# A change to a kernel

A Trainium2 kernel in Tile for eight cores. Each change is traced through the code before it is run; then its result is given, and at the end why.

## The inputs

From the reference program:

~~~python
kernel_name = 'mk_audio_tower_d2_tok_audfeat512_r4_1dc763'
~~~

The reference program's inputs, by name, type and shape, before any split over the cores:

~~~text
x: bfloat16 [64, 256, 64]
L0_tok_weight: bfloat16 [128, 192]
L0_tok_bias: bfloat16 [1, 128]
L0_attn_W_v: bfloat16 [128, 128]
L0_attn_W_theta: bfloat16 [128, 128]
L0_ffn_Wq: bfloat16 [1024, 128]
L0_ffn_bq: bfloat16 [1024]
L0_ffn_keys: bfloat16 [8, 2, 128, 64]
L0_ffn_w_down_embed: bfloat16 [16384, 128]
L0_ffn_w_up_embed: bfloat16 [16384, 128]
L1_attn_Wq: bfloat16 [128, 512]
L1_attn_Wk: bfloat16 [128, 512]
L1_attn_Wv: bfloat16 [128, 512]
L1_attn_Wo: bfloat16 [512, 128]
L1_attn_bo: bfloat16 [128]
L1_ffn_attn_w: bfloat16 [128, 1]
L1_ffn_attn_b: bfloat16 [1]
L1_ffn_gate_w: bfloat16 [128, 8]
L1_ffn_gate_b: bfloat16 [8]
L1_ffn_w1: bfloat16 [8, 128, 512]
L1_ffn_b1: bfloat16 [8, 512]
L1_ffn_w2: bfloat16 [8, 512, 128]
L1_ffn_b2: bfloat16 [8, 128]
~~~

## The kernel

This version passes the check below.

~~~python
import numpy as np
import ml_dtypes
import concourse.bass as bass
import concourse.tile as tile
from concourse import mybir
BF = mybir.dt.bfloat16
F32 = mybir.dt.float32
I32 = mybir.dt.int32
U32 = mybir.dt.uint32
ALU = mybir.AluOpType
ACTF = mybir.ActivationFunctionType
AX = mybir.AxisListType
PSUM = bass.MemoryType.PSUM
DRAM = bass.MemoryType.DRAM
B, S, D = 8, 85, 128
N = B * S
HALF = 4 * S
def input_shard_spec():
    return {"x": (("core_a", "core_b", "hbm"), None, None)}
class K:
    def __init__(self, tc, ins, outs):
        self.tc, self.nc, self.ins, self.outs = tc, tc.nc, ins, outs
    def const(self, arr, dt, name):
        nc = self.nc
        t = self.wp.tile(list(arr.shape), dt, name=name)
        src = nc.inline_tensor(arr, name="c_" + name)
        nc.scalar.dma_start(out=t[:], in_=src[tuple(slice(None) for _ in arr.shape)])
        return t
    def pin(self):
        self.nc.scalar.preload_act_table_set("natural_log_exp_and_others")
    def bankpair(self):
        return self.psX.tile([128, 2, 512], F32, name="px2")
    def bank(self, dt=F32):
        return self.psM.tile([128, 512 if dt == F32 else 1024], dt, name="pm")
    def bankc(self, dt=F32):
        return self.psC.tile([128, 512 if dt == F32 else 1024], dt, name="pc")
    def layernorm(self, h, out, lo, hi):
        nc = self.nc
        n = hi - lo
        hb = self.lp.tile([128, HALF], BF, name="ln_hb")
        nc.scalar.copy(hb[:, 0:n], h[:, lo:hi])
        ps = self.bankpair()
        mp, vp = ps[:, 0, 0:n], ps[:, 1, 0:n]
        nc.tensor.matmul(mp, self.onesd[:], hb[:, 0:n], start=True, stop=True)
        xc = self.lp.tile([128, HALF], F32, name="ln_xc")
        nc.vector.tensor_tensor(out=xc[:, 0:n], in0=h[:, lo:hi], in1=mp, op=ALU.subtract)
        yield
        nc.scalar.activation(out=hb[:, 0:n], in_=xc[:, 0:n], func=ACTF.Square)
        nc.tensor.matmul(vp, self.onesd[:], hb[:, 0:n], start=True, stop=True)
        rs = self.lp.tile([128, HALF], F32, name="ln_rs")
        yield
        nc.scalar.activation(out=rs[:, 0:n], in_=vp, func=ACTF.Ln, bias=self.eps[:])
        nc.scalar.activation(out=rs[:, 0:n], in_=rs[:, 0:n], func=ACTF.Exp, scale=-0.5)
        nc.vector.tensor_tensor(out=out[:, lo:hi], in0=xc[:, 0:n], in1=rs[:, 0:n], op=ALU.mult)
    def run(self):
        tc, nc, ins = self.tc, self.nc, self.ins
        from contextlib import ExitStack
        with ExitStack() as es:
            P = lambda **k: es.enter_context(tc.tile_pool(**k))
            T = dict(reuse_waits="tile")
            self.wp = P(name="w", bufs=1)
            self.psX = P(name="psX", bufs=2, space=PSUM)
            self.psM = P(name="psM", bufs=2, space=PSUM)
            self.psC = P(name="psC", bufs=2, space=PSUM)
            self.dp = P(name="dram", bufs=1, space=DRAM)
            self.lp = P(name="lnp", bufs=2, **T)
            self.ip = P(name="gidx", bufs=1, **T)
            self.gp = P(name="g", bufs=4, **T)
            self.gt2 = P(name="g2", bufs=2, **T)
            with ExitStack() as ds:
                D = lambda **k: ds.enter_context(tc.tile_pool(**k))
                self.pw = D(name="pw", bufs=1, **T)
                self.sp = D(name="ps", bufs=2, **T)
                with (tc.tile_pool(name="fw", bufs=1, **T) as self.fw, tc.tile_pool(name="fs", bufs=2, **T) as self.fs,
                      tc.tile_pool(name="wdn", bufs=4, **T) as self.wdp, tc.tile_pool(name="il", bufs=3, **T) as self.ilp):
                    self.setup()
                    self.front_weights()
                    for _ in zip(self.front(0), self.front(1)):
                        pass
                    self.peer_weights()
                    self.build_tables()
                self.gxp = D(name="gx", bufs=2, **T)
                self.op = D(name="oh", bufs=2, **T)
                self.dense()
            with tc.tile_pool(name="bw", bufs=1, **T) as self.bw, tc.tile_pool(name="bs", bufs=2, **T) as self.sp:
                self.load_back()
                with tc.manual_schedule(engines={mybir.EngineType.PE, mybir.EngineType.Activation, mybir.EngineType.DVE}):
                    for b0, b1 in GROUPS:
                        self.drive(self.back(b0, b1))
    def drive(self, gen):
        for cost in gen:
            self.clock += cost
            if cost:
                self.step()
    def step(self):
        live = []
        for c in self.live:
            if next(c, None) is not None:
                live.append(c)
        self.live = live
        if self.gchunks and self.gpos <= self.clock:
            self.start_chunk()
    def start_chunk(self):
        c = self.gather_chunk(*self.gchunks.pop(0))
        next(c)
        self.live.append(c)
        self.gpos += 7.8
    def flush(self, n):
        while self.gchunks and self.gchunks[0][0] < n:
            self.clock = max(self.clock, self.gpos)
            self.step()
        while self.live:
            self.step()
    def setup(self):
        tc, nc, ins, wp = self.tc, self.nc, self.ins, self.wp
        bf = ml_dtypes.bfloat16
        self.pin()
        self.xt = [self.fw.tile([S, 4, 192], BF, name="xt%d" % k) for k in range(2)]
        for k in (1, 0):
            nc.sync.dma_start(out=self.xt[k][:], in_=ins["x"][4 * k:4 * k + 4, 0:255, :].rearrange("b (n t) d -> n b (t d)", t=3))
        self.tw = self.fw.tile([128, 192], BF, name="tw")
        nc.scalar.dma_start(out=self.tw[:], in_=ins["L0_tok_weight"][:, :])
        self.identb = self.const(np.eye(128).astype(bf), BF, "identb")
        self.wv0 = self.fw.tile([128, 2, 128], BF, name="wv0")
        nc.scalar.dma_start(out=self.wv0[:, 0, :], in_=ins["L0_attn_W_theta"][:, :])
        nc.scalar.dma_start(out=self.wv0[:, 1, :], in_=ins["L0_attn_W_v"][:, :])
        self.tb = self.fw.tile([1, 128], BF, name="tb")
        nc.scalar.dma_start(out=self.tb[:], in_=ins["L0_tok_bias"][:, :])
        self.onesd = wp.tile([128, 128], BF, name="onesd")
        nc.vector.memset(self.onesd[:], 1.0 / 128)
        self.ones = wp.tile([128, HALF], BF, name="ones")
        nc.vector.memset(self.ones[:], 1.0)
        self.eps = wp.tile([128, 1], F32, name="eps")
        nc.vector.memset(self.eps[:], 1e-5)
        self.keys = self.fw.tile([128, 16, 64], BF, name="keys")
        nc.sync.dma_start(out=self.keys[:], in_=ins["L0_ffn_keys"].rearrange("h c e f -> e (h c) f"))
        self.pwq = self.fw.tile([128, 8, 128], BF, name="pwq")
        nc.sync.dma_start(out=self.pwq[:], in_=ins["L0_ffn_Wq"].rearrange("(h p) d -> p h d", p=128))
        self.pbq = self.fw.tile([8, 128], BF, name="pbq")
        nc.scalar.dma_start(out=self.pbq[:], in_=ins["L0_ffn_bq"].rearrange("(h p) -> h p", p=128))
        self.codes = wp.tile([128, 128], I32, name="codes")
        nc.gpsimd.iota(self.codes[:], [[1, 128]], base=0, channel_multiplier=0)
        self.identf = self.const(np.eye(128).astype(np.float32), F32, "identf")
        self.wdn, self.wu = [], self.pw.tile([128, 128, 128], BF, name="wu")
        wd = ins["L0_ffn_w_down_embed"].rearrange("(i j) d -> i j d", j=128)
        wu = ins["L0_ffn_w_up_embed"].rearrange("(i j) d -> i j d", j=128)
        for c in range(8):
            js = slice(c * 16, c * 16 + 16)
            nc.sync.dma_start(out=self.wu[:, js, :], in_=wu[:, js, :])
            t = self.wdp.tile([128, 16, 128], BF, name="wdn")
            nc.sync.dma_start(out=t[:], in_=wd[:, js, :])
            self.wdn.append(t)
        self.table = self.dp.tile([16384, 256], BF, name="table")
        self.iota = self.pw.tile([128, 128, CP], BF, name="iota")
        nc.gpsimd.iota(self.iota[:], [[1, 128], [0, CP]], base=0, channel_multiplier=0, allow_small_or_imprecise_dtypes=True)
    def load_back(self):
        nc, ins, wp = self.nc, self.ins, self.bw
        bf = ml_dtypes.bfloat16
        def row(name, n, src):
            t = wp.tile([1, n], BF, name=name)
            nc.sync.dma_start(out=t[:], in_=src)
            return t
        one = lambda ap: ap.rearrange("(a b) -> a b", a=1)
        self.aw = []
        for k in "qkv":
            t = wp.tile([128, 512], BF, name="aw" + k)
            nc.sync.dma_start(out=t[:], in_=ins["L1_attn_W" + k][:, :])
            self.aw.append(t)
        self.awo = wp.tile([128, 4, 128], BF, name="awo")
        nc.sync.dma_start(out=self.awo[:], in_=ins["L1_attn_Wo"].rearrange("(c p) o -> p c o", p=128))
        self.wp, keep = wp, self.wp
        self.mask = self.const(np.triu(np.ones((S, S))).astype(bf), BF, "mask")
        bo = np.zeros((128, 2))
        bo[0:64, 0] = 1
        bo[64:128, 1] = 1
        self.bones = self.const(bo.astype(bf), BF, "bones")
        self.wp = keep
        self.abo = row("abo", 128, one(ins["L1_attn_bo"]))
        self.faw = row("faw", 128, ins["L1_ffn_attn_w"].rearrange("d a -> a d"))
        self.fab = row("fab", 1, one(ins["L1_ffn_attn_b"]))
        self.fgb = row("fgb", 8, one(ins["L1_ffn_gate_b"]))
        self.fgw = wp.tile([128, 8], BF, name="fgw")
        nc.sync.dma_start(out=self.fgw[:], in_=ins["L1_ffn_gate_w"][:, :])
        bb = wp.tile([40, 128], BF, name="bb")
        nc.sync.dma_start(out=bb[0:32, :], in_=ins["L1_ffn_b1"].rearrange("e (c p) -> (e c) p", p=128))
        nc.sync.dma_start(out=bb[32:40, :], in_=ins["L1_ffn_b2"][:, :])
        self.w1 = wp.tile([128, 8, 512], BF, name="w1")
        nc.sync.dma_start(out=self.w1[:], in_=ins["L1_ffn_w1"].rearrange("e d h -> d e h"))
        self.w2 = wp.tile([128, 32, 128], BF, name="w2")
        nc.sync.dma_start(out=self.w2[:], in_=ins["L1_ffn_w2"].rearrange("e (c p) o -> p (e c) o", p=128))
        pt = self.bank(BF)
        nc.tensor.transpose(pt[:, 0:40], bb[:], self.identb[0:40, 0:40])
        self.b12 = wp.tile([128, 40], F32, name="b12")
        nc.vector.tensor_copy(out=self.b12[:], in_=pt[:, 0:40])
        pa = self.bank()
        nc.tensor.matmul(pa[:, 0:128], self.faw[:], self.ones[0:1, 0:128], start=True, stop=True)
        self.awb = wp.tile([128, 128], BF, name="awb")
        nc.vector.tensor_copy(out=self.awb[:], in_=pa[:, 0:128])
        self.fabr = wp.tile([1, 128], BF, name="fabr")
        nc.vector.tensor_copy(out=self.fabr[:], in_=self.fab[:].to_broadcast([1, 128]))
        nc.tensor.matmul(pa[:, 128:136], self.ones[0:1, 0:128], self.fgb[:], start=True, stop=True)
        self.gbb = wp.tile([128, 8], F32, name="gbb")
        nc.vector.tensor_copy(out=self.gbb[:], in_=pa[:, 128:136])
        self.xn1 = wp.tile([128, N], BF, name="xn1")
        self.xn2 = wp.tile([128, N], BF, name="xn2")
        self.gates = wp.tile([128, 8, 8], F32, name="gates")
    def front_weights(self):
        nc = self.nc
        self.wt1 = self.fw.tile([128, 128], BF, name="wt1")
        self.wt2 = self.fw.tile([64, 128], BF, name="wt2")
        self.wtv = self.fw.tile([128, 256], BF, name="wtv")
        pt = self.bank(BF)
        nc.tensor.transpose(pt[:, 0:128], self.tw[:, 0:128], self.identb[:])
        nc.tensor.transpose(pt[0:64, 128:256], self.tw[:, 128:192], self.identb[:])
        nc.tensor.transpose(pt[:, 256:384], self.wv0[:, 0, :], self.identb[:])
        nc.tensor.transpose(pt[:, 384:512], self.wv0[:, 1, :], self.identb[:])
        nc.vector.tensor_copy(out=self.wt1[:], in_=pt[:, 0:128])
        nc.vector.tensor_copy(out=self.wt2[:], in_=pt[0:64, 128:256])
        nc.scalar.copy(self.wtv[:], pt[:, 256:512])
        self.h = self.wp.tile([128, N], F32, name="h")
        self.q = self.wp.tile([128, N], BF, name="q")
        self.xn0 = self.fw.tile([128, N], BF, name="xn0")
        self.onesS = self.fw.tile([S, S], BF, name="onesS")
        nc.vector.memset(self.onesS[:], 1.0 / S)
    def front(self, hf):
        nc, sp = self.nc, self.fs
        h, q, xn = self.h, self.q, self.xn0
        lo, hi = hf * HALF, hf * HALF + HALF
        p1, p2 = self.bank(BF), self.bankc(BF)
        for j in range(4):
            nc.tensor.transpose(p1[:, j * 86:j * 86 + S], self.xt[hf][:, j, 0:128], self.identb[0:S, 0:S])
            nc.tensor.transpose(p2[0:64, j * 86:j * 86 + S], self.xt[hf][:, j, 128:192], self.identb[0:S, 0:S])
        yield
        s1 = sp.tile([128, 4, S], BF, name="s1")
        s2 = sp.tile([64, 4, S], BF, name="s2")
        nc.vector.tensor_copy(out=s1[:], in_=p1[:, 0:344].rearrange("p (b n) -> p b n", b=4)[:, :, 0:S])
        nc.scalar.copy(s2[:], p2[0:64, 0:344].rearrange("p (b n) -> p b n", b=4)[:, :, 0:S])
        ph = self.bank()
        nc.tensor.matmul(ph[:, 0:HALF], self.wt1[:], s1[:].rearrange("p b n -> p (b n)"), start=True, stop=False)
        nc.tensor.matmul(ph[:, 0:HALF], self.wt2[:], s2[:].rearrange("p b n -> p (b n)"), start=False, stop=False)
        nc.tensor.matmul(ph[:, 0:HALF], self.tb[:], self.ones[0:1, 0:HALF], start=False, stop=True)
        nc.vector.tensor_copy(out=h[:, lo:hi], in_=ph[:, 0:HALF])
        yield
        for _ in self.layernorm(h, xn, lo, hi):
            yield
        tv = sp.tile([S, 4, 256], BF, name="tv")
        pv = self.bankpair()
        for j in range(4):
            b = hf * 4 + j
            nc.tensor.matmul(pv[0:S, j // 2, (j % 2) * 256:(j % 2) * 256 + 256], xn[:, b * S:b * S + S], self.wtv[:], start=True, stop=True)
        nc.scalar.copy(tv[:, 0:2, :], pv[0:S, 0, :].rearrange("p (a b) -> p a b", a=2))
        nc.vector.tensor_copy(out=tv[:, 2:4, :], in_=pv[0:S, 1, :].rearrange("p (a b) -> p a b", a=2))
        yield
        pk = self.bank()
        for j in range(4):
            nc.tensor.matmul(pk[:, j * 128:j * 128 + 128], tv[:, j, 0:128], tv[:, j, 128:256], start=True, stop=True)
        kv = sp.tile([128, 4, 128], BF, name="kv")
        nc.scalar.mul(kv[:], pk[:].rearrange("p (a b) -> p a b", a=4), 1.0 / (S * float(np.sqrt(128.0))))
        po = self.bankc()
        for j in range(4):
            b = hf * 4 + j
            o = po[:, j * S:j * S + S]
            nc.tensor.matmul(o, tv[:, j, 128:256], self.onesS[:], start=True, stop=False)
            nc.tensor.matmul(o, kv[:, j, :], xn[:, b * S:b * S + S], start=False, stop=True)
        nc.vector.tensor_tensor(out=h[:, lo:hi], in0=h[:, lo:hi], in1=po[:, 0:HALF], op=ALU.add)
        yield
        for _ in self.layernorm(h, q, lo, hi):
            yield
        yield
    def peer_weights(self):
        nc, wp = self.nc, self.wp
        kt = self.fw.tile([128, 8, 128], BF, name="kt")
        pt = self.bankc(BF)
        for hh in range(8):
            nc.tensor.transpose(pt[:, hh * 128:(hh + 1) * 128], self.keys[:, 2 * hh:2 * hh + 2, :].rearrange("e c f -> e (c f)"), self.identb[:])
        nc.vector.tensor_copy(out=kt[:], in_=pt[:].rearrange("p (a b) -> p a b", a=8))
        pb = self.bank(BF)
        nc.tensor.transpose(pb[:, 0:8], self.pbq[:], self.identb[0:8, 0:8])
        bq = self.fw.tile([128, 8], BF, name="bqT")
        nc.vector.tensor_copy(out=bq[:], in_=pb[:, 0:8])
        M = self.pw.tile([128, 8, 2, 128], BF, name="M")
        bias = self.pw.tile([1, 8, 2, 128], BF, name="bias")
        for g in range(2):
            pm = self.bankpair()
            for j in range(4):
                hh = g * 4 + j
                for c in range(2):
                    pr = slice(c * 64, c * 64 + 64)
                    nc.tensor.matmul(pm[:, c, j * 128:(j + 1) * 128], self.pwq[pr, hh, :], kt[pr, hh, :], start=True, stop=True)
            src = pm[:].rearrange("p c (a b) -> p a c b", a=4)
            nc.scalar.copy(M[:, g * 4:g * 4 + 4, 0, :], src[:, :, 0, :])
            nc.vector.tensor_copy(out=M[:, g * 4:g * 4 + 4, 1, :], in_=src[:, :, 1, :])
        for g in range(2):
            pm = self.bankpair()
            for j in range(4):
                hh = g * 4 + j
                for c in range(2):
                    pr = slice(c * 64, c * 64 + 64)
                    nc.tensor.matmul(pm[0:1, c, j * 128:(j + 1) * 128], bq[pr, hh:hh + 1], kt[pr, hh, :], start=True, stop=True)
            nc.scalar.copy(bias[:, g * 4:g * 4 + 4, :, :], pm[0:1].rearrange("p c (a b) -> p a c b", a=4))
        self.M, self.bias = M, bias
    def build_tables(self):
        nc = self.nc
        tv = self.table[:, :].rearrange("(i j) (s d) -> i j s d", j=128, s=2)
        self.wdT = self.pw.tile([128, 128, 128], BF, name="wdT")
        for c in range(8):
            js = slice(c * 16, c * 16 + 16)
            il = self.ilp.tile([128, 16, 2, 128], BF, name="il")
            nc.vector.tensor_copy(out=il[:, :, 0, :], in_=self.wdn[c][:])
            nc.vector.tensor_copy(out=il[:, :, 1, :], in_=self.wu[:, js, :])
            nc.gpsimd.dma_start(out=tv[:, js, :, :], in_=il[:])
            for k in range(2):
                pt = self.bankc(BF)
                for j in range(8):
                    nc.tensor.transpose(pt[:, j * 128:(j + 1) * 128], self.wdn[c][:, k * 8 + j, :], self.identb[:])
                dst = self.wdT[:, c * 16 + k * 8:c * 16 + k * 8 + 8, :]
                nc.scalar.copy(dst, pt[:].rearrange("p (a b) -> p a b", b=128))
    def route(self, n0, T, ex):
        nc, sp = self.nc, self.sp
        Mf = self.M[:].rearrange("d h c e -> d (h c e)")
        bf = self.bias[:].rearrange("d h c e -> d (h c e)")
        v = sp.tile([128, 8, 2, 8], F32, name="v16")
        for j in range(4):
            ps = self.bank()
            nc.tensor.matmul(ps[0:T, :], self.q[:, n0:n0 + T], Mf[:, j * 512:(j + 1) * 512], start=True, stop=False)
            nc.tensor.matmul(ps[0:T, :], self.ones[0:1, 0:T], bf[:, j * 512:(j + 1) * 512], start=False, stop=True)
            sc = sp.tile([128, 4, 128], I32, name="sc")
            nc.vector.scalar_tensor_tensor(out=sc[0:T], in0=ps[0:T, :].bitcast(I32).rearrange("p (a b) -> p a b", a=4), scalar=-128, in1=self.codes[0:T].unsqueeze(1).to_broadcast([T, 4, 128]), op0=ALU.bitwise_and, op1=ALU.bitwise_or)
            for g in range(4):
                nc.vector.max(out=v[0:T, j * 2 + g // 2, g % 2, :], in_=sc[0:T, g, :].bitcast(F32))
        c1 = sp.tile([128, 8, 8], I32, name="c1")
        c2 = sp.tile([128, 8, 8], I32, name="c2")
        nc.vector.tensor_scalar(out=c1[0:T], in0=v[0:T, :, 0, :].bitcast(I32), scalar1=127, scalar2=7, op0=ALU.bitwise_and, op1=ALU.logical_shift_left)
        nc.vector.tensor_scalar(out=c2[0:T], in0=v[0:T, :, 1, :].bitcast(I32), scalar1=127, scalar2=None, op0=ALU.bitwise_and)
        sm = sp.tile([128, 8, 20], F32, name="sm")
        cc = sp.tile([128, 8, 20], I32, name="cc")
        for (a0, na, nb, o) in ((0, 1, 8, 0), (1, 1, 4, 8), (2, 2, 2, 12), (4, 4, 1, 16)):
            shp = [T, 8, na, nb]
            def bc(ap_a, ap_b):
                return ap_a.unsqueeze(3).to_broadcast(shp), ap_b.unsqueeze(2).to_broadcast(shp)
            if na == 1:
                A = lambda t: t.to_broadcast([T, 8, nb])
                sa, sb = v[0:T, :, 0, a0:a0 + 1].to_broadcast([T, 8, nb]), v[0:T, :, 1, 0:nb]
                ca, cb = c1[0:T, :, a0:a0 + 1].to_broadcast([T, 8, nb]), c2[0:T, :, 0:nb]
                so, co = sm[0:T, :, o:o + nb], cc[0:T, :, o:o + nb]
            elif nb == 1:
                sa, sb = v[0:T, :, 0, a0:a0 + na], v[0:T, :, 1, 0:1].to_broadcast([T, 8, na])
                ca, cb = c1[0:T, :, a0:a0 + na], c2[0:T, :, 0:1].to_broadcast([T, 8, na])
                so, co = sm[0:T, :, o:o + na], cc[0:T, :, o:o + na]
            else:
                sa, sb = bc(v[0:T, :, 0, a0:a0 + na], v[0:T, :, 1, 0:nb])
                ca, cb = bc(c1[0:T, :, a0:a0 + na], c2[0:T, :, 0:nb])
                so = sm[0:T, :, o:o + 4].rearrange("p h (a b) -> p h a b", a=na)
                co = cc[0:T, :, o:o + 4].rearrange("p h (a b) -> p h a b", a=na)
            nc.vector.tensor_tensor(out=so, in0=sa, in1=sb, op=ALU.add)
            nc.vector.tensor_tensor(out=co, in0=ca, in1=cb, op=ALU.bitwise_or)
        nc.vector.scalar_tensor_tensor(out=sm[0:T].bitcast(I32), in0=sm[0:T].bitcast(I32), scalar=-16384, in1=cc[0:T], op0=ALU.bitwise_and, op1=ALU.bitwise_or)
        top = sp.tile([128, 8, 8], F32, name="top")
        for hh in range(8):
            nc.vector.max(out=top[0:T, hh, :], in_=sm[0:T, hh, :])
        code = self.ip.tile([128, 8, 8], I32, name="code%d" % n0)
        nc.vector.tensor_scalar(out=code[0:T], in0=top[0:T].bitcast(I32), scalar1=16383, scalar2=None, op0=ALU.bitwise_and)
        nc.vector.tensor_scalar(out=top[0:T].bitcast(I32), in0=top[0:T].bitcast(I32), scalar1=-16384, scalar2=8192, op0=ALU.bitwise_and, op1=ALU.bitwise_or)
        nc.vector.tensor_tensor(out=ex[0:T], in0=top[0:T], in1=top[0:T, :, 0:1].to_broadcast([T, 8, 8]), op=ALU.subtract)
        return code
    def soft(self, name):
        nc = self.nc
        ex = self.ip.tile([128, 3, 8, 8], F32, name="ex" + name)
        nc.gpsimd.memset(ex[:], 0.0)
        return ex
    def softmax(self, ex):
        nc = self.nc
        nc.scalar.activation(out=ex[:], in_=ex[:], func=ACTF.Exp)
        es = self.sp.tile([128, 3, 8], F32, name="es")
        nc.vector.tensor_reduce(out=es[:], in_=ex[:], axis=AX.X, op=ALU.add)
        nc.vector.reciprocal(out=es[:], in_=es[:])
        wt = self.sp.tile([128, 3, 64], BF, name="wt")
        nc.vector.tensor_tensor(out=wt[:].rearrange("p r (h k) -> p r h k", h=8), in0=ex[:], in1=es[:].unsqueeze(3).to_broadcast([128, 3, 8, 8]), op=ALU.mult)
        return wt
    def gather_idx(self, n0, T, code):
        nc, sp = self.nc, self.sp
        P = T // 2
        cw = sp.tile([128, 64], F32, name="cw")
        nc.vector.tensor_copy(out=cw[0:T, :].rearrange("p (h k) -> p h k", h=8), in_=code[0:T])
        pt = self.bank()
        nc.tensor.transpose(pt[0:64, 0:T], cw[0:T, :], self.identf[0:T, 0:T])
        idx = self.ip.tile([128, 64], U32, name="idx%d" % n0)
        pv = pt[0:64, 0:T].rearrange("p (a t) -> p a t", t=2)
        for t in range(2):
            nc.vector.tensor_copy(out=idx[t * 64:t * 64 + 64, 0:P], in_=pv[:, :, t])
        return idx
    def gather_wm(self, n0, T, wt, idx):
        nc, sp = self.nc, self.sp
        P = T // 2
        wm = self.ip.tile([128, 64, 2], BF, name="wm%d" % n0)
        nc.vector.memset(wm[:], 0.0)
        pt = self.bank(BF)
        nc.tensor.transpose(pt[0:64, 0:T], wt[0:T, :], self.identb[0:T, 0:T])
        pv = pt[0:64, 0:T].rearrange("p (a t) -> p a t", t=2)
        for t in range(2):
            nc.vector.tensor_copy(out=wm[t * 64:t * 64 + 64, 0:P, t], in_=pv[:, :, t])
        return [(n0 + 2 * c0, min(CH, P - c0), idx, wm, c0) for c0 in range(0, P, CH)]
    def gather_chunk(self, n0, n, idx, wm, c0):
        nc = self.nc
        g = self.gp.tile([128, CH, 256], BF, name="g")
        for j in range(n):
            nc.gpsimd.indirect_dma_start(out=g[:, j, :], out_offset=None, in_=self.table[:, :], in_offset=bass.IndirectOffsetOnAxis(ap=idx[:, c0 + j:c0 + j + 1], axis=0))
        pg = self.bankc(BF)
        for j in range(n):
            nc.tensor.transpose(pg[:, j * 128:(j + 1) * 128], g[:, j, 0:128], self.identb[:])
        gt = self.gt2.tile([128, CH, 128], BF, name="gt")
        nc.scalar.copy(gt[:, 0:n, :], pg[:, 0:n * 128].rearrange("p (a b) -> p a b", b=128))
        yield 1
        pxo = self.bank()
        px, po = pxo[:, 0:2 * n], pxo[:, 32:32 + 2 * n]
        for j in range(n):
            nc.tensor.matmul(px[:, 2 * j:2 * j + 2], gt[:, j, :], self.q[:, n0 + 2 * j:n0 + 2 * j + 2], start=True, stop=True)
        ge = self.gt2.tile([128, 2 * CH], BF, name="ge")
        if self.in_back:
            x = self.gt2.tile([128, 2 * CH], F32, name="gex")
            u = self.gt2.tile([128, 2 * CH], F32, name="geu")
            x, u = x[:, 0:2 * n], u[:, 0:2 * n]
            nc.vector.tensor_copy(out=x, in_=px)
            nc.vector.tensor_tensor(out=u, in0=x, in1=x, op=ALU.mult)
            nc.vector.tensor_scalar(out=u, in0=u, scalar1=0.044715, scalar2=1.0, op0=ALU.mult, op1=ALU.add)
            nc.vector.tensor_tensor(out=u, in0=u, in1=x, op=ALU.mult)
            nc.scalar.activation(out=u, in_=u, func=ACTF.Exp, scale=-2.0 * float(np.sqrt(2.0 / np.pi)))
            nc.vector.tensor_scalar(out=u, in0=u, scalar1=1.0, scalar2=None, op0=ALU.add)
            nc.vector.reciprocal(out=u, in_=u)
            nc.vector.tensor_tensor(out=ge[:, 0:2 * n], in0=u, in1=x, op=ALU.mult)
        else:
            nc.scalar.activation(out=ge[:, 0:2 * n], in_=px, func=ACTF.Gelu_apprx_tanh)
        V = self.gt2.tile([128, 2 * CH], BF, name="V")
        nc.vector.tensor_tensor(out=V[:, 0:2 * n], in0=ge[:, 0:2 * n], in1=wm[:, c0:c0 + n, :].rearrange("p a t -> p (a t)"), op=ALU.mult)
        yield 1
        for j in range(n):
            nc.tensor.matmul(po[:, 2 * j:2 * j + 2], g[:, j, 128:256], V[:, 2 * j:2 * j + 2], start=True, stop=True)
        hv = self.h[:, n0:n0 + 2 * n]
        nc.vector.tensor_tensor(out=hv, in0=hv, in1=po, op=ALU.add)
    def dense_ij(self, n0, T, code):
        nc, sp = self.nc, self.sp
        P = T // 2
        ij = sp.tile([128, 2, 64], I32, name="ij")
        cf = code[0:T].rearrange("p h k -> p (h k)")
        nc.vector.tensor_scalar(out=ij[0:T, 0, :], in0=cf, scalar1=7, scalar2=None, op0=ALU.logical_shift_right)
        nc.vector.tensor_scalar(out=ij[0:T, 1, :], in0=cf, scalar1=127, scalar2=None, op0=ALU.bitwise_and)
        cw = sp.tile([128, 2, 64], BF, name="cwb")
        nc.vector.tensor_copy(out=cw[0:T], in_=ij[0:T])
        pt = self.bank(BF)
        nc.tensor.transpose(pt[:, 0:T], cw[0:T].rearrange("p a b -> p (a b)"), self.identb[0:T, 0:T])
        ijw = self.ip.tile([128, 3, 64], BF, name="ijw%d" % n0)
        for k in range(2):
            pv = pt[k * 64:k * 64 + 64, 0:T].rearrange("p (a t) -> p a t", t=2)
            for t in range(2):
                nc.vector.tensor_copy(out=ijw[t * 64:t * 64 + 64, k, 0:P], in_=pv[:, :, t])
        return ijw
    def dense_w(self, T, wt, ijw):
        nc = self.nc
        P = T // 2
        pt = self.bank(BF)
        nc.tensor.transpose(pt[0:64, 0:T], wt[0:T, :], self.identb[0:T, 0:T])
        pv = pt[0:64, 0:T].rearrange("p (a t) -> p a t", t=2)
        for t in range(2):
            nc.vector.tensor_copy(out=ijw[t * 64:t * 64 + 64, 2, 0:P], in_=pv[:, :, t])
    def dense_x(self, n0, T, gx):
        nc = self.nc
        for j0 in range(0, 128, 8):
            ps = self.bankpair()
            for j in range(8):
                nc.tensor.matmul(ps[:, j // 4, (j % 4) * T:(j % 4 + 1) * T], self.wdT[:, j0 + j, :], self.q[:, n0:n0 + T], start=True, stop=True)
            nc.scalar.activation(out=gx[:, 0:T, j0:j0 + 8].rearrange("p n (a j) -> p a j n", a=2), in_=ps[:, :, 0:4 * T].rearrange("p a (j n) -> p a j n", n=T), func=ACTF.Gelu_apprx_tanh)
            yield
    def onehot(self, k, c0):
        nc = self.nc
        cn = min(CP, DT[k][1] // 2 - c0)
        A = self.op.tile([128, 128, CP], BF, name="ohA")
        Bm = self.op.tile([128, 128, CP], BF, name="ohB")
        bc = lambda m: self.ijw[k][:, m, c0:c0 + cn].unsqueeze(1).to_broadcast([128, 128, cn])
        io = self.iota[:, :, 0:cn]
        self.AB = A, Bm
        nc.vector.tensor_tensor(out=A[:, :, 0:cn], in0=io, in1=bc(0), op=ALU.is_equal)
        yield
        nc.vector.tensor_tensor(out=A[:, :, 0:cn], in0=A[:, :, 0:cn], in1=bc(2), op=ALU.mult)
        yield
        nc.vector.tensor_tensor(out=Bm[:, :, 0:cn], in0=io, in1=bc(1), op=ALU.is_equal)
    def g_matmul(self, k, c0, g0, n, AB):
        A, Bm = AB
        pg = self.bankpair()
        for j in range(n):
            for t in range(2):
                pr = slice(t * 64, t * 64 + 64)
                self.nc.tensor.matmul(pg[:, t, j * 128:(j + 1) * 128], A[pr, :, g0 + j], Bm[pr, :, g0 + j], start=True, stop=True)
        return pg
    def g_apply(self, pg, k, c0, g0, n, direct):
        nc = self.nc
        src = pg[:, :, 0:n * 128].rearrange("p t (j e) -> p j t e", e=128)
        r0 = 2 * (c0 + g0)
        gv = self.gx[k][:, r0:r0 + 2 * n, :]
        if direct:
            gq = gv.rearrange("p (j t) e -> p j t e", t=2)
            nc.vector.tensor_tensor(out=gq, in0=src, in1=gq, op=ALU.mult)
        else:
            gs = self.op.tile([128, 8, 128], BF, name="gs")
            nc.scalar.copy(gs[:, 0:2 * n, :].rearrange("p (j t) e -> p j t e", t=2), src)
            nc.vector.tensor_tensor(out=gv, in0=gs[:, 0:2 * n, :], in1=gv, op=ALU.mult)
    def up(self, k):
        nc = self.nc
        n0, T = DT[k]
        po = self.bankc()
        for j in range(128):
            nc.tensor.matmul(po[:, 0:T], self.wu[:, j, :], self.gx[k][:, 0:T, j], start=(j == 0), stop=(j == 127))
            if j % 32 == 31 and j < 127:
                yield
        nc.vector.tensor_tensor(out=self.h[:, n0:n0 + T], in0=self.h[:, n0:n0 + T], in1=po[:, 0:T], op=ALU.add)
        yield
    def dense(self):
        nc, tc = self.nc, self.tc
        self.in_back = False
        self.gchunks, self.live = [], []
        self.clock, self.gpos = 0.0, 0.0
        self.gx = gx = [self.gxp.tile([128, 114, 128], BF, name="gx") for _ in DT[:2]]
        xg = [self.dense_x(*DT[k], gx[k]) for k in range(2)]
        def xs(k, n):
            for _ in range(n):
                next(xg[k], None)
        exg, exd = self.soft("g"), self.soft("d")
        idx = []
        for k, t in enumerate(GT):
            code = self.route(*t, exg[:, k])
            idx.append(self.gather_idx(*t, code))
            xs(0, 5)
        wt = self.softmax(exg)
        for k, t in enumerate(GT):
            self.gchunks += self.gather_wm(*t, wt[:, k, :], idx[k])
        xs(0, 16)
        ijw = self.ijw = []
        for k, t in enumerate(DT):
            code = self.route(*t, exd[:, k])
            ijw.append(self.dense_ij(*t, code))
            for _ in self.gather_chunk(*self.gchunks.pop(0)):
                pass
            xs(1, 5)
        wt = self.softmax(exd)
        for k, t in enumerate(DT):
            self.dense_w(t[1], wt[:, k, :], ijw[k])
        xs(1, 16)
        self.clock = self.gpos = 0.0
        E = mybir.EngineType
        with tc.manual_schedule(engines={E.PE, E.Activation, E.DVE}):
            chunks = [(k, c0) for k, t in enumerate(DT) for c0 in range(0, t[1] // 2, CP)]
            for _ in self.onehot(*chunks[0]):
                pass
            AB = {chunks[0]: self.AB}
            groups = []
            for ci, (k, c0) in enumerate(chunks):
                cn = min(CP, DT[k][1] // 2 - c0)
                groups += [(ci, k, c0, g0, min(4, cn - g0)) for g0 in range(0, cn, 4)]
            oh, ohk = None, None
            ups, x2 = [], None
            pg = self.g_matmul(*groups[0][1:], AB[chunks[0]])
            for i, (ci, k, c0, g0, n) in enumerate(groups):
                if g0 == 0:
                    if oh is not None:
                        for _ in oh:
                            pass
                    oh = None
                    if ci + 1 < len(chunks):
                        oh, ohk = self.onehot(*chunks[ci + 1]), chunks[ci + 1]
                        next(oh)
                        AB[ohk] = self.AB
                last = i + 1 == len(groups) or groups[i + 1][0] != ci
                if last and oh is not None:
                    for _ in oh:
                        pass
                    oh = None
                self.g_apply(pg, k, c0, g0, n, i % 4 == 3)
                if i + 1 < len(groups):
                    nx = groups[i + 1]
                    pg = self.g_matmul(*nx[1:], AB[chunks[nx[0]]])
                if oh is not None:
                    next(oh, None)
                if ups and i % 15 >= 2:
                    if next(ups[0], 1) == 1:
                        ups.pop(0)
                        if k == 1:
                            gx.append(self.gxp.tile([128, 114, 128], BF, name="gx"))
                            x2 = self.dense_x(*DT[2], gx[2])
                if x2 is not None:
                    next(x2, None)
                    next(x2, None)
                if i + 1 == len(groups) or groups[i + 1][1] != k:
                    ups.append(self.up(k))
                self.clock += 1.75
                self.step()
            for u in ups:
                for _ in u:
                    pass
        self.in_back = True
    def back(self, b0, b1):
        nc = self.nc
        lo, hi = b0 * S, b1 * S
        n, nb = hi - lo, b1 - b0
        self.flush(hi)
        xn = self.xn1
        self.pin()
        for _ in self.layernorm(self.h, xn, lo, hi):
            pass
        yield 3.0
        ek = self.sp.tile([128, 4, HALF], BF, name="ek")
        at = self.sp.tile([128, 4, HALF], BF, name="at")
        for c2 in range(2):
            pk = self.bankpair()
            for a in range(2):
                c = 2 * c2 + a
                nc.tensor.matmul(pk[:, a, 0:n], self.aw[1][:, c * 128:(c + 1) * 128], xn[:, lo:hi], start=True, stop=True)
            nc.scalar.activation(out=ek[:, 2 * c2:2 * c2 + 2, 0:n], in_=pk[:, :, 0:n], func=ACTF.Exp)
        for b in range(b0, b1, 2):
            for _ in zip(*[self.attn_seq(c * S, c * S - lo, ek, at) for c in (b, b + 1)]):
                yield 1.2
        po = self.bankc()
        for c in range(4):
            nc.tensor.matmul(po[:, 0:n], self.awo[:, c, :], at[:, c, 0:n], start=(c == 0), stop=False)
        nc.tensor.matmul(po[:, 0:n], self.abo[:], self.ones[0:1, 0:n], start=False, stop=True)
        nc.vector.tensor_tensor(out=self.h[:, lo:hi], in0=po[:, 0:n], in1=self.h[:, lo:hi], op=ALU.add)
        yield 1.0
        self.gate(b0, b1)
        yield 8.0
        for _ in self.experts(b0, b1):
            yield 0
        self.clock += 16.0
        yield 2.0
    def attn_seq(self, c0, l0, ek, at):
        nc, sp = self.nc, self.sp
        xs = self.xn1[:, c0:c0 + S]
        ls = slice(l0, l0 + S)
        pqv = self.bankpair()
        nc.tensor.matmul(pqv[0:S, 0, :], xs, self.aw[0][:], start=True, stop=True)
        nc.tensor.matmul(pqv[0:S, 1, :], xs, self.aw[2][:], start=True, stop=True)
        va = sp.tile([S, 8, 65], BF, name="va")
        nc.vector.memset(va[:, :, 64:65], 1.0)
        nc.scalar.copy(va[:, :, 0:64], pqv[0:S, 1, :].rearrange("p (h e) -> p h e", h=8))
        pq = pqv[0:S, 0, :].rearrange("p (h e) -> p h e", h=8)
        qm = sp.tile([S, 8], F32, name="qm")
        nc.vector.tensor_reduce(out=qm[:], in_=pq, axis=AX.X, op=ALU.max)
        yield 1
        qs = sp.tile([S, 8, 64], F32, name="qs")
        nc.vector.tensor_tensor(out=qs[:], in0=pq, in1=qm[:].unsqueeze(2).to_broadcast([S, 8, 64]), op=ALU.subtract)
        qe = sp.tile([S, 8, 64], BF, name="qe")
        nc.scalar.activation(out=qe[:], in_=qs[:], func=ACTF.Exp)
        yield 1
        pt = self.bank(BF)
        for c in range(4):
            nc.tensor.transpose(pt[:, c * 86:c * 86 + S], qe[:, 2 * c:2 * c + 2, :].rearrange("p a b -> p (a b)"), self.identb[0:S, 0:S])
        qt = sp.tile([128, 4, S], BF, name="qt")
        nc.scalar.copy(qt[:], pt[:, 0:344].rearrange("p (c n) -> p c n", c=4)[:, :, 0:S])
        yield 1
        sT = sp.tile([S, 2, 4, S], BF, name="sT")
        pss = self.bankpair()
        for c in range(4):
            for a in range(2):
                pr = slice(a * 64, a * 64 + 64)
                nc.tensor.matmul(pss[0:S, a, c * S:(c + 1) * S], ek[pr, c, ls], qt[pr, c, :], start=True, stop=True)
        yield 1
        for a in range(2):
            nc.vector.tensor_tensor(out=sT[:, a], in0=pss[0:S, a, 0:4 * S].rearrange("m (c n) -> m c n", c=4), in1=self.mask[:].unsqueeze(1).to_broadcast([S, 4, S]), op=ALU.mult)
        yield 1
        pn = self.bankpair()
        for c in range(4):
            nc.tensor.matmul(pn[0:S, 0, 264 + 2 * c:266 + 2 * c], qt[:, c, :], self.bones[:], start=True, stop=True)
        for hh in range(8):
            nc.tensor.matmul(pn[0:S, hh // 4, (hh % 4) * 65:(hh % 4) * 65 + 65], sT[:, hh % 2, hh // 2, :], va[:, hh, :], start=True, stop=True)
        yield 1
        z = sp.tile([S, 2, 4], F32, name="qz")
        nc.scalar.mul(z[:], pn[0:S, 0, 264:272].rearrange("p (g h) -> p g h", g=2), 8e-3)
        nv = pn[0:S, :, 0:260].rearrange("p g (h e) -> p g h e", h=4)
        rr = sp.tile([S, 2, 4], F32, name="rr")
        nc.vector.tensor_tensor(out=rr[:], in0=nv[:, :, :, 64], in1=z[:], op=ALU.max)
        nc.vector.reciprocal(out=rr[:], in_=rr[:])
        ao = sp.tile([S, 8, 64], BF, name="ao")
        nc.vector.tensor_tensor(out=ao[:].rearrange("p (g h) e -> p g h e", g=2), in0=nv[:, :, :, 0:64], in1=rr[:].unsqueeze(3).to_broadcast([S, 2, 4, 64]), op=ALU.mult)
        yield 1
        pa = self.bank(BF)
        for c in range(4):
            nc.tensor.transpose(pa[:, c * 86:c * 86 + S], ao[:, 2 * c:2 * c + 2, :].rearrange("p a b -> p (a b)"), self.identb[0:S, 0:S])
        nc.scalar.copy(at[:, :, ls], pa[:, 0:344].rearrange("p (c n) -> p c n", c=4)[:, :, 0:S])
        yield 1
    def gate(self, b0, b1):
        nc, sp = self.nc, self.sp
        lo, hi = b0 * S, b1 * S
        n, nb = hi - lo, b1 - b0
        xn = self.xn2
        for _ in self.layernorm(self.h, xn, lo, hi):
            pass
        PB = 32 * nb
        ps = self.bankpair()
        a, lg = ps[0:PB, 0, 0:S], ps[:, 1, 0:9 * nb].rearrange("p (b e) -> p b e", e=9)
        gt = ps[0:S, 0, 128:128 + 8 * nb].rearrange("p (b e) -> p b e", e=8)
        for b in range(nb):
            xb = xn[:, lo + b * S:lo + b * S + S]
            o = ps[32 * b:32 * b + 32, 0, 0:S]
            nc.tensor.matmul(o, self.awb[:, 0:32], xb, start=True, stop=False, tile_position=(0, 32 * b))
            nc.tensor.matmul(o, self.fabr[:, 0:32], self.ones[0:1, 0:S], start=False, stop=True, tile_position=(0, 32 * b))
        for b in range(nb):
            nc.tensor.matmul(gt[:, b, :], xn[:, lo + b * S:lo + b * S + S], self.fgw[:], start=True, stop=True)
        m = sp.tile([128, 1], F32, name="fm")
        nc.vector.tensor_reduce(out=m[0:PB], in_=a, axis=AX.X, op=ALU.max)
        nc.vector.tensor_scalar(out=m[0:PB], in0=m[0:PB], scalar1=-1.0, scalar2=None, op0=ALU.mult)
        ea = sp.tile([128, S], F32, name="fea")
        nc.scalar.activation(out=ea[0:PB], in_=a, func=ACTF.Exp, bias=m[0:PB])
        gs = sp.tile([S, 4, 9], F32, name="gsm")
        nc.vector.memset(gs[:], 1.0)
        nc.vector.tensor_copy(out=gs[:, 0:nb, 0:8], in_=gt)
        pt = self.bank()
        nc.tensor.transpose(pt[0:S, 0:PB], ea[0:PB], self.identf[0:PB, 0:PB])
        aT = sp.tile([S, 4, 128], F32, name="faT")
        nc.vector.tensor_copy(out=aT[:, 0:nb], in_=pt[0:S, 0:PB].rearrange("p (b k) -> p b k", k=32)[:, :, 0:1].to_broadcast([S, nb, 128]))
        for b in range(nb):
            nc.tensor.matmul(lg[:, b, :], aT[:, b, :], gs[:, b, :], start=True, stop=True)
        z = sp.tile([128, 4], F32, name="fz")
        z = z[:, 0:nb]
        gl = sp.tile([128, 4, 8], F32, name="fgl")
        gl = gl[:, 0:nb]
        bc = lambda ap: ap.to_broadcast([128, nb, 8])
        nc.vector.reciprocal(out=z.unsqueeze(2), in_=lg[:, :, 8:9])
        nc.vector.tensor_tensor(out=gl, in0=lg[:, :, 0:8], in1=bc(z.unsqueeze(2)), op=ALU.mult)
        nc.vector.tensor_tensor(out=gl, in0=gl, in1=self.gbb[:].unsqueeze(1).to_broadcast([128, nb, 8]), op=ALU.add)
        t8 = sp.tile([128, 4, 8], F32, name="t8")
        for b in range(nb):
            nc.vector.max(out=t8[:, b, :], in_=gl[:, b, :])
        ge = sp.tile([128, 4, 8], F32, name="fge")
        ge = ge[:, 0:nb]
        nc.vector.tensor_tensor(out=ge, in0=gl, in1=bc(t8[:, 0:nb, 0:1]), op=ALU.subtract)
        nc.scalar.activation(out=ge, in_=ge, func=ACTF.Exp)
        mk = sp.tile([128, 4, 8], F32, name="mk")
        mk = mk[:, 0:nb]
        nc.vector.tensor_tensor(out=mk, in0=gl, in1=bc(t8[:, 0:nb, 1:2]), op=ALU.is_ge)
        nc.vector.tensor_tensor(out=mk, in0=ge, in1=mk, op=ALU.mult)
        nc.vector.tensor_reduce(out=z, in_=ge, axis=AX.X, op=ALU.add)
        z2 = sp.tile([128, 4], F32, name="fz2")
        z2 = z2[:, 0:nb]
        nc.vector.tensor_reduce(out=z2, in_=mk, axis=AX.X, op=ALU.add)
        nc.vector.scalar_tensor_tensor(out=z, in0=z, scalar=1e-9, in1=z2, op0=ALU.mult, op1=ALU.add)
        nc.vector.reciprocal(out=z, in_=z)
        nc.vector.tensor_tensor(out=self.gates[:, b0:b1, :], in0=mk, in1=bc(z.unsqueeze(2)), op=ALU.mult)
    def experts(self, b0, b1):
        nc, sp = self.nc, self.sp
        lo, hi = b0 * S, b1 * S
        n, nb = hi - lo, b1 - b0
        xs = self.xn2[:, lo:hi]
        prev = None
        def finish(e, p2):
            eo = sp.tile([128, HALF], F32, name="eo")
            nc.scalar.activation(out=eo[:, 0:n], in_=p2[:, 0:n], func=ACTF.Gelu, bias=self.b12[:, 32 + e:33 + e])
            for b in range(nb):
                bs = slice(b * S, b * S + S)
                hs = slice(lo + b * S, lo + b * S + S)
                nc.vector.scalar_tensor_tensor(out=self.h[:, hs], in0=eo[:, bs], scalar=self.gates[:, b0 + b, e:e + 1], in1=self.h[:, hs], op0=ALU.mult, op1=ALU.add)
        def first(e, c2):
            ps = self.bankpair()
            for a in range(2):
                c = c2 * 2 + a
                nc.tensor.matmul(ps[:, a, 0:n], self.w1[:, e, c * 128:(c + 1) * 128], xs, start=True, stop=True)
            return ps
        units = [(e, c2) for e in range(8) for c2 in range(2)]
        pend = first(*units[0])
        for u, (e, c2) in enumerate(units):
            if c2 == 0:
                ht = sp.tile([128, 4, HALF], BF, name="ht")
            ps = pend
            if u + 1 < 16:
                pend = first(*units[u + 1])
            for a in range(2):
                c = c2 * 2 + a
                nc.scalar.activation(out=ht[:, c, 0:n], in_=ps[:, a, 0:n], func=ACTF.Gelu, bias=self.b12[:, e * 4 + c:e * 4 + c + 1])
            if c2 == 0 and prev is not None:
                finish(*prev)
            if c2 == 1:
                p2 = self.bank()
                for c in range(4):
                    nc.tensor.matmul(p2[:, 0:n], self.w2[:, e * 4 + c, :], ht[:, c, 0:n], start=(c == 0), stop=(c == 3))
                prev = (e, p2)
                yield
        finish(*prev)
        f = n // S
        hb = sp.tile([128, HALF], BF, name="hb")
        nc.vector.tensor_copy(out=hb[:, 0:n], in_=self.h[:, lo:hi])
        pt = self.bank(BF)
        hv = hb[:, 0:n].rearrange("d (p f) -> d f p", f=f)
        for j in range(f):
            nc.tensor.transpose(pt[0:S, j * 128:(j + 1) * 128], hv[:, j, :], self.identb[:])
        mine = self.bw.tile([128, f * 128], BF, name="mine%d" % b0)
        every = self.bw.tile([128, 8, f * 128], BF, name="every%d" % b0)
        nc.gpsimd.memset(mine[64:128, :], 0.0)
        nc.scalar.copy(mine[0:S, :], pt[0:S, 0:f * 128])
        tc = self.tc
        with tc.collective(replica_groups=[list(range(8))], shared_outs=[every[:]], sems=1) as cc:
            (recv,) = cc.sems
            cc.remote_dma_broadcast_einops(every[:], mine[:], remote_sem=recv, repeat="R p f -> S p R f")
            cc.wait_inc(recv, 16, acquire=[every[:]])
        ov = self.outs[0].rearrange("(r b) n d -> r (b n d)", r=8)[:, lo * 128:hi * 128].rearrange("r (p f) -> p r f", p=S)
        nc.sync.dma_start(out=ov, in_=every[0:S])
CP, CH = 12, 8
DT = [(0, 114), (114, 114), (228, 112)]
GT = [(340, 114), (454, 114), (568, 112)]
GROUPS = [(0, 4), (4, 6), (6, 8)]
def kernel(tc, ins, outs):
    K(tc, ins, outs).run()
~~~

## The check

Each version is built for the chip and then run in the instruction-level simulator with its race detector on. The run must end, and the outputs must be finite and agree with the reference within bounds. A version can fail by a data race, a semaphore race, a deadlock, NaN or inf, wrong values, a read of memory that it has not written, or a refusal by the build. The simulator fills memory that was never written with NaN and refuses most reads of bytes that still belong to an earlier tile. Tile gives a tile its slot at its first write; tiles of one tag take their slots in the order in which the code first writes them, while other ready work may be reordered; a deadlock over slots is found when the kernel is built.

## Change 1, to the kernel above

~~~diff
--- before.py
+++ after.py
@@ -469,7 +469,7 @@
             for j in range(8):
                 nc.tensor.matmul(ps[:, j // 4, (j % 4) * T:(j % 4 + 1) * T], self.wdT[:, j0 + j, :], self.q[:, n0:n0 + T], start=True, stop=True)
             nc.scalar.activation(out=gx[:, 0:T, j0:j0 + 8].rearrange("p n (a j) -> p a j n", a=2), in_=ps[:, :, 0:4 * T].rearrange("p a (j n) -> p a j n", n=T), func=ACTF.Gelu_apprx_tanh)
-            yield
+            yield 1
     def onehot(self, k, c0):
         nc = self.nc
         cn = min(CP, DT[k][1] // 2 - c0)
@@ -509,10 +509,9 @@
         po = self.bankc()
         for j in range(128):
             nc.tensor.matmul(po[:, 0:T], self.wu[:, j, :], self.gx[k][:, 0:T, j], start=(j == 0), stop=(j == 127))
-            if j % 32 == 31 and j < 127:
-                yield
+            if j % 8 == 7:
+                yield 1
         nc.vector.tensor_tensor(out=self.h[:, n0:n0 + T], in0=self.h[:, n0:n0 + T], in1=po[:, 0:T], op=ALU.add)
-        yield
     def dense(self):
         nc, tc = self.nc, self.tc
         self.in_back = False
@@ -579,17 +578,20 @@
                     pg = self.g_matmul(*nx[1:], AB[chunks[nx[0]]])
                 if oh is not None:
                     next(oh, None)
-                if ups and i % 15 >= 2:
-                    if next(ups[0], 1) == 1:
+                for _ in range(2 if i % 15 == 14 else 1):
+                    if ups and next(ups[0], None) is None:
                         ups.pop(0)
-                        if k == 1:
-                            gx.append(self.gxp.tile([128, 114, 128], BF, name="gx"))
-                            x2 = self.dense_x(*DT[2], gx[2])
-                if x2 is not None:
-                    next(x2, None)
-                    next(x2, None)
+                    if x2 is not None:
+                        next(x2, None)
                 if i + 1 == len(groups) or groups[i + 1][1] != k:
-                    ups.append(self.up(k))
+                    for u in ups:
+                        for _ in u:
+                            pass
+                    ups = [self.up(k)]
+                    x2 = None
+                    if k == 0:
+                        gx.append(gx[0])
+                        x2 = self.dense_x(*DT[2], gx[0])
                 self.clock += 1.75
                 self.step()
             for u in ups:
@@ -614,9 +616,19 @@
                 c = 2 * c2 + a
                 nc.tensor.matmul(pk[:, a, 0:n], self.aw[1][:, c * 128:(c + 1) * 128], xn[:, lo:hi], start=True, stop=True)
             nc.scalar.activation(out=ek[:, 2 * c2:2 * c2 + 2, 0:n], in_=pk[:, :, 0:n], func=ACTF.Exp)
-        for b in range(b0, b1, 2):
-            for _ in zip(*[self.attn_seq(c * S, c * S - lo, ek, at) for c in (b, b + 1)]):
-                yield 1.2
+        todo = list(range(b0, b1))
+        live = []
+        tick = 0
+        while todo or live:
+            if tick % 2 == 0 and todo:
+                c = todo.pop(0)
+                live.append([0, self.attn_seq(c * S, c * S - lo, ek, at)])
+            for e in sorted(live, key=lambda e: (1, 4, 6, 7, 2, 3, 5, 0).index(e[0])):
+                next(e[1])
+                e[0] += 1
+            live = [e for e in live if e[0] < 8]
+            tick += 1
+            yield 1.3
         po = self.bankc()
         for c in range(4):
             nc.tensor.matmul(po[:, 0:n], self.awo[:, c, :], at[:, c, 0:n], start=(c == 0), stop=False)
@@ -802,6 +814,6 @@
 CP, CH = 12, 8
 DT = [(0, 114), (114, 114), (228, 112)]
 GT = [(340, 114), (454, 114), (568, 112)]
-GROUPS = [(0, 4), (4, 6), (6, 8)]
+GROUPS = [(0, 4), (4, 8)]
 def kernel(tc, ins, outs):
     K(tc, ins, outs).run()
~~~

### Trace

1. The diff, hunk by hunk.
   - `dense_x` yields 1 instead of nothing (the value `None`).
   - `up` yields after every 8 of its 128 matmuls (psC bank `po`); the trailing yield after the add into `self.h` goes.
   - `dense`, group loop: `up` and `x2` advance one step per group, two when `i % 15 == 14`. At a tile change the old `up` is drained, and `gx[2]` becomes `gx[0]` itself, with `dense_x(*DT[2], gx[0])` writing into it. No third `gx` tile is made.
   - `back`: four `attn_seq` generators are started two ticks apart and advanced in state order (1,4,6,7,2,3,5,0). Tags touched: `px2` (psX, 2 slots), `pm` (psM, 2 slots), and `va`, `qm`, `qs`, `qe`, `qt`, `sT`, `qz`, `rr`, `ao` in pool `bs`, 2 slots each.
   - `GROUPS` becomes (0,4),(4,8). The second group has n = 340 and nb = 4, with tiles `mine4` and `every4`.

2. Group counts in `dense`. DT[0] and DT[1] have 57 pairs each: chunks of 12,12,12,12,9, three groups each, so 15 groups. DT[2] has 56 pairs: 12 four times and 8, so 14 groups. Thus i = 0..14 is k = 0, 15..29 is k = 1, 30..43 is k = 2.

3. Does `dense_x` overwrite columns of `gx[0]` that `up(0)` has not yet read? Both start at the end of i = 14. For i = 15..28 each takes one step, and at i = 29 two, 16 in all. One step of `up` issues j = 8s..8s+7, and only then does the step of `x2` write `gx[:, 0:T, j0:j0 + 8]` with j0 = 8s. The read precedes the overwrite in the code for every block, and Tile tracks a write after a read on the same tile. The question closes at `if ups and next(ups[0], None) is None:` standing before `next(x2, None)`.

4. Is `gx[2]` complete when k = 2 begins? `x2` has 16 yields, one after each j0 in 0,8,...,120; the 16th step at i = 29 writes the last block. `x2 = None` follows in that iteration. `up(0)` has also yielded 16 times, and its add into `h` comes from the draining loop `for u in ups`. At i = 30 `g_apply` reads a complete tile. `up(1)` gets 14 steps during k = 2 and is drained at i = 43; `up(2)` is drained after the loop. No block is missed.

5. PSUM in that loop: `pg` of the next group holds one psX slot and `dense_x` takes the other. Its ACT read follows directly in the same step, so two steps in a row reuse that slot in order. `up` holds one psC bank; a gather chunk takes and releases the other within its first stage. Fits.

6. The second group, (4,8). `mine4` is 4·128·2 = 1024 B and `every4` is 8·1024 B = 8 KiB, the sum of what two groups of two took. `gate` and `experts` with nb = 4 have the same shapes as group (0,4). `flush(680)` runs every remaining chunk first. Nothing new in shape.

7. Stages of `attn_seq`, by state:
   - 0: `pqv` (psX) matmuls; `nc.vector.memset(va[:, :, 64:65], 1.0)`; ACT copies bank 1 of `pqv` into `va`; `qm` reads bank 0.
   - 1: DVE `qs` reads `pq`, the last read of `pqv`; ACT `qe`.
   - 2: `pt` (psM), `qt`.
   - 3: `pss` (psX) matmuls.
   - 4: DVE writes `sT` from `pss`.
   - 5: `pn` (psX) matmuls read `qt`, `sT` and `va[:, hh, :]`.
   - 6: DVE and ACT read `pn`; `ao` is made.
   - 7: `pa` (psM), `at`.
   
   Eight `next` calls, states 0..7, do all of it; `e[0] < 8` then drops the generator with no work left over.

8. Ticks in group (0,4). Sequence c starts at tick 2c. Tick 4 runs state 4 of seq 0, state 2 of seq 1, state 0 of seq 2 in that order. Tick 5 runs state 1 of seq 2, state 3 of seq 1, state 5 of seq 0.

9. psX alone by this order: after tick 4 only `pqv(2)` is live; tick 5 state 1 should free it, then `pss(1)` and `pn(0)` take two slots; tick 6 frees both before `pqv(3)`. On its own, that tag is balanced, and the sort order evidently serves it.

10. psM: `pt` and `pa` are each taken and read within one state. A gather chunk holds `pxo` across one step, and `step` advances live chunks in order and starts at most one more, so one bank stays free. Closes.

11. `va` has 2 slots from `tc.tile_pool(name="bs", bufs=2, **T) as self.sp`. Its life runs from state 0 to state 5. `va(0)` lives over ticks 0..5, `va(1)` over 2..7, and `va(2)` is first written at tick 4. Three overlap in code order. Does `va(2)` merely wait, or does the wait close a cycle?

12. The whole of `back` runs under `with tc.manual_schedule(engines={... PE, ... Activation, ... DVE})`, so the order on those three engines is taken to be the code's order. Following it:
    - DVE at tick 4 reaches the memset of `va(2)`. Both slots are held, and the earlier is freed only when the `pn(0)` matmuls, the last readers of `va(0)`, have run at tick 5.
    - PE at tick 5 issues `pss(1)`, which takes the psX slot not held by `pqv(2)`. Then `pn(0)` needs a psX slot. The holders are `pqv(2)` and `pss(1)`.
    - `pqv(2)` is freed after the ACT copy into `va(2)`, the `qm(2)` reduce and the `qs(2)` subtract. The copy needs the very `va` slot that is missing, and `qm` and `qs` stand behind the memset on DVE.
    - `pss(1)` is freed by the `sT(1)` multiplies at tick 6, also behind the memset on DVE.
    
    So the memset waits for `pn(0)`, and `pn(0)` waits for reads that stand behind the memset.

13. Could something else break the cycle? Moving `sT(1)` ahead of the memset would, but the manual schedule fixes DVE. The Trainium skill's PSUM page says the VectorE queue is strict FIFO, so the chip does not reorder it either. The replaced `zip` over pairs never had more than two `va` tiles alive, which is why two slots sufficed.

14. Other tags: `qt` lives states 2..5; `qt(2)` is first written at tick 6, after `pn(0)` at tick 5. `sT` lives states 4..5. `qm`, `qs`, `qe`, `qz`, `rr` and `ao` each span at most one state boundary. Only `va` exceeds its slots.

15. Weighing: the `dense` reuse of `gx[0]` is ordered and complete, and the regrouping is sound. The third `va` in a two-slot tag, met by the third sequence of the first back group, closes a wait cycle through psX on every schedule the manual order permits. The forecast is a deadlock over slots, found when the kernel is built.

Verdict before the run: it deadlocks (chance of passing: 5 in 100).

### Result

The version deadlocked.

~~~text
concourse.bass_interp.DeadlockException: Deadlock detected!
Tile g_4114 (needed by I-4117, InstDMACopy from kernel.py::407) is waiting for a slot of tag 'g' (without tag= or offset=, a tile's tag is its name) of pool 'g' (bufs=4); all of that tag's slots are held by g_3464, g_3669, g_3796, g_4047.
Tile va_3459 (needed by I-3460, InstMemset from kernel.py::652) is waiting for a slot of tag 'va' (without tag= or offset=, a tile's tag is its name) of pool 'bs' (bufs=2); all of that tag's slots are held by va_3378, va_3428.
Tile px2_3514 (needed by I-3515, InstMatmult from kernel.py::681) is waiting for a slot of tag 'px2' (without tag= or offset=, a tile's tag is its name) of pool 'psX' (bufs=2); all of that tag's slots are held by px2_3456, px2_3505.
If the tiles on a line above must be live at the same time, raise bufs= for their tag or give some of them another tag.
Core 0, ins I-3463, InstTensorReduce from kernel.py::656 deadlocked waiting for instruction I-3461, InstTensorCopy from kernel.py::653 to complete in instruction I-3463
Core 0, ins I-3463, InstTensorReduce from kernel.py::656 deadlocked waiting for instruction I-3460, InstMemset from kernel.py::652 to start in instruction I-3463
Core 0, ins I-3499, InstTensorCopy from kernel.py::412 deadlocked waiting for instruction I-3461, InstTensorCopy from kernel.py::653 to start in instruction I-3499
Core 0, ins I-3501, InstTensorTensor from kernel.py::659 deadlocked waiting for instruction I-3461, InstTensorCopy from kernel.py::653 to complete in instruction I-3501
Core 0, ins I-3501, InstTensorTensor from kernel.py::659 deadlocked waiting for instruction I-3463, InstTensorReduce from kernel.py::656 to complete in instruction I-3501
Core 0, ins I-3503, InstActivation from kernel.py::661 deadlocked waiting for instruction I-3501, InstTensorTensor from kernel.py::659 to complete in instruction I-3503
[cut]
~~~

## Trying a fix

Step 12 found it: va_3459 waits behind va_3378 and va_3428, while px2_3514 waits behind px2_3456 and px2_3505, at `va = sp.tile([S, 8, 65], BF, name="va")`. A third overlapping `va` needs a slot; alternating two tags gives one and keeps the staggered order.

~~~diff
--- before.py
+++ after.py
@@ -649,5 +649,5 @@
         nc.tensor.matmul(pqv[0:S, 0, :], xs, self.aw[0][:], start=True, stop=True)
         nc.tensor.matmul(pqv[0:S, 1, :], xs, self.aw[2][:], start=True, stop=True)
-        va = sp.tile([S, 8, 65], BF, name="va")
+        va = sp.tile([S, 8, 65], BF, name="va%d" % (c0 // S % 2))
         nc.vector.memset(va[:, :, 64:65], 1.0)
         nc.scalar.copy(va[:, :, 0:64], pqv[0:S, 1, :].rearrange("p (h e) -> p h e", h=8))
~~~

Sequences 0 and 2 share one tag and 1 and 3 the other, so no tag has more than its two slots in use, and the memset no longer waits for `pn`. Two more slots cost 2080 bytes of each partition. The tags `qt`, `sT`, `px2` and `pm` balance by count. The remaining risk is a second fault in the `gx[0]` reuse or the four-sequence second group, which the deadlock hid. Chance of passing: 91 in 100.

The patched version passed the check.

The pass confirms that a slot for the third `va` closes the fault and that the counts for the other tags hold; the `gx[0]` reuse and the group of four passed along with it, none of them tested alone, and the patched version was not run on a chip. The patch cures the fault, adds no order and gives up only SBUF space: the two slots hold 2080 bytes of each partition, and 2112 once each is padded to a multiple of 32. A third slot for all of pool `bs` should serve too, at more space.

## Why change 1 failed

The rule, from the code and the message: a tag with fewer slots than tiles alive in the issued order makes a later first write wait, and under a kept engine order that wait deadlocks when the release it needs depends on work behind the waiting write. Before the change, `zip` ran the sequences in pairs and finished one pair before the next, so two `va` slots sufficed.

On a chip. The build stops while the instructions are being ordered, so no program exists and nothing reaches a chip.

The trace in hindsight. The forecast of a deadlock was right. Steps 11 and 12 decided it and hold. Step 12 took the kept code order under the manual schedule as given, and the message bears it out. Steps 3 to 6 closed the `gx[0]` reuse (14 single steps and 2 more at i = 29) and the regrouping, and steps 9, 10 and 14 cleared the other tags; the patched version keeps all of that and meets the check.

To carry over. When a loop over pairs becomes a staggered pipeline under a fixed engine order, count for each tag the ticks from first write to last read against the start interval. Where that needs more slots than the tag has, follow whether the release that the first write waits for depends on work behind that write, here through the reads that free PSUM slots.
